# A change to a kernel

A Trainium2 kernel in raw Bass. Each change is traced through the code before it is run; then its result is given, and at the end why.

## The inputs

The reference program's inputs, by name, type and shape:

~~~text
L0_attn_x: float32 [2, 1024, 128]
L0_attn_Wq: float32 [128, 128]
L0_attn_Wk: float32 [128, 128]
L0_attn_Wv: float32 [128, 128]
L0_attn_Wo: float32 [128, 128]
L0_attn_W_down_kv: float32 [128, 32]
L0_attn_W_up_k: float32 [32, 128]
L0_attn_W_up_v: float32 [32, 128]
L0_ffn_router_w: float32 [128, 8]
L0_ffn_w1: float32 [8, 128, 512]
L0_ffn_w2: float32 [8, 512, 128]
L1_attn_attn_norm_w: float32 [128]
L1_attn_Wq: float32 [128, 1024]
L1_attn_Wk: float32 [128, 1024]
L1_attn_Wv: float32 [128, 1024]
L1_attn_Wo: float32 [1024, 128]
L1_attn_attn_out_norm_w: float32 [128]
L1_attn_mlp_norm_w: float32 [128]
L1_attn_Wgate: float32 [128, 512]
L1_attn_Wup: float32 [128, 512]
L1_attn_Wdown: float32 [512, 128]
L1_ffn_router_w: float32 [8, 128]
L1_ffn_wg: float32 [8, 128, 512]
L1_ffn_wu: float32 [8, 128, 512]
L1_ffn_wd: float32 [8, 512, 128]
~~~

## The kernel

This version passes the check below. Parts that the changes do not touch are left out, as marked.

~~~python
from contextlib import ExitStack
import numpy as np
import concourse.bass as bass
from concourse import mybir
ALU = mybir.AluOpType
ACT = mybir.ActivationFunctionType
AX = mybir.AxisListType.X
F32 = mybir.dt.float32
BF16 = mybir.dt.bfloat16
I32 = mybir.dt.int32
P = 128
B, S, D = 2, 1024, 128
T = B * S
NT = T // P
# ... lines 15 to 17 left out
GH = 4
# ... lines 19 to 23 left out
NPART = 3
# ... lines 25 to 32 left out
def load_rows(eng, dram, stack, group, half, side, a, k, loaded):
    at = (a * NPART + k) * HD
    rows = dram["parts"][side, half, (a, k)[side], group, :, :, :]
    eng.dma_start(stack[at:at + HD, half, side, :, :], rows.rearrange("h r t -> r h t")).then_inc(loaded, 16)
LOADS = 2 * NPART * NPART
def host_constants():
# ... lines 39 to 44 left out
    rest = np.where(u > 0, np.exp(2 * c * u.astype(np.float32)), 1.0).astype(np.float32)
    ident = np.eye(P, dtype=np.float32)
    before = (p[:, None] < p[None, :]).astype(np.float32)
    return {
        "c_ramp": np.ascontiguousarray(np.broadcast_to(ramp[None], (P, 2, S))),
        "c_bound": bound, "c_rest": rest, "c_ident": ident, "c_before": before,
# ... lines 51 to 60 stand in the diff
    }
def tools(nc, ctx, last=False):
    stage = nc.next_id()
    taken = []
    def zero():
        numbers = sorted(s.num for s in taken)
        begin = 0
        for n in range(1, len(numbers) + 1):
            if n == len(numbers) or numbers[n] != numbers[n - 1] + 1:
                nc.sync.sem_clear(range(numbers[begin], numbers[n - 1] + 1))
                begin = n
    if not last:
        ctx.callback(zero)
    def sb(name, shape, dt=F32):
        return ctx.enter_context(nc.sbuf_tensor(f"{name}_{stage}", shape, dt))
    def ps(name, shape, dt=F32):
        return ctx.enter_context(nc.psum_tensor(f"{name}_{stage}", shape, dt))
    def sem(name):
        taken.append(ctx.enter_context(nc.semaphore(f"{name}_{stage}")))
        return taken[-1]
# ... lines 81 to 88 left out
    def __init__(self, k, turn=0):
        self.k, self.turn = k, turn
# ... lines 91 to 93 left out
def attention(nc, mem, dram, io):
    with ExitStack() as ctx:
        sb, ps, sem = tools(nc, ctx)
        NU = SB * GH + SB // 2
        HALF = S // 2
        NA = SB * GH * 2
# ... lines 100 to 117 left out
        rest, ident, v_src, o_src = mem["rest"], mem["ident"], mem["v_src"], mem["o_src"]
# ... lines 119 to 125 left out
        spare = stack[2][:, :, :, :, :].rearrange("p a b h t -> p (a b h t)")
# ... lines 127 to 137 left out
        bank = [score[0][:, 0:HALF], score[0][:, HALF:S], score[1][:, 0:HALF], score[1][:, HALF:S],
                out_ps[:, 0:HALF], out_ps[:, HALF:S], row[:, 0, :], row[:, 1, :]]
# ... lines 140 to 149 left out
        stored = [sem(f"stored{b}") for b in range(B)]
        squared, reached, summed, judged, settled = (sem(n) for n in ("squared", "reached", "summed", "judged", "settled"))
# ... lines 152 to 178 left out
        for n, (kind, tile, h) in enumerate(units):
# ... lines 180 to 200 left out
        orders = {(begin, early): merge(begin, early) for begin in (0, EARLY) for early in (0, EARLY)}
# ... lines 202 to 718 left out
def attention_general(nc, mem, dram, io):
    with ExitStack() as ctx:
        sb, ps, sem = tools(nc, ctx)
# ... lines 722 to 725 left out
        top, neg, denom, inv = (sb(n, [P, 1]) for n in ("top", "neg", "denom", "inv"))
        score, turned_ps, out_ps = ps("score", [P, S]), ps("turned", [P, S]), ps("out", [P, HD])
        loaded, tables, set_up, scored, steps, maxed, exped, turned, t_copied, weighted, done = (
            sem(n) for n in ("loaded", "tables", "set_up", "scored", "steps", "maxed", "exped", "turned", "t_copied",
                             "weighted", "done"))
        ident, v_src, o_src = mem["ident"], mem["v_src"], mem["o_src"]
# ... lines 732 to 748 left out
        def _(sp):
            with general(sp):
                sp.dma_start(bound[:, :], io["c_bound"]).then_inc(tables, 16)
                sp.wait_ge(tables, 16)
                with sp.Fori(0, NG) as g:
                  with sp.Fori(0, GH) as h:
                    hold(sp, done, g * (GH * SB) + h * SB + 1)
                    for a in range(NPART):
                        sp.dma_start(queries[a * NPART * HD:(a + 1) * NPART * HD, :],
                                     parts[0, 0, a, g, h, :, :].unsqueeze(0).to_broadcast([NPART, HD, S])).then_inc(loaded, 16)
                        for k in range(NPART):
                            at = (a * NPART + k) * HD
# ... lines 761 to 791 left out
        def _(dve):
            def body(g, h, shift, n):
                base = n * STEPS
                def step(k, ins):
                    ins.then_inc(steps, 1)
                    hold(dve, steps, base + k)
                hold(dve, scored, n + 1)
                dve.tensor_copy(raw[:, :], score[:, :]).then_inc(steps, 1)
                def at(table):
# ... lines 801 to 815 left out
                dve.tensor_scalar(o_heads[:, g, h, (SB - 1) - shift, :], out_ps[:, :], inv[:, 0:1], None, ALU.mult).then_inc(done, 1)
            with general(dve):
# ... lines 818 to 820 left out
                dve.sem_inc(done, 1)
# ... lines 822 to 833 left out
def attention_output(nc, mem, io):
    with ExitStack() as ctx:
        sb, ps, sem = tools(nc, ctx)
# ... lines 837 to 841 left out
        stat_steps = sem("stat_steps")
        ident, o_src, x, y = mem["ident"], mem["o_src"], mem["x_tok"], mem["y"]
        block = ctx.enter_context(nc.Block())
        @block.sync
# ... lines 846 to 859 stand in the diff
            for c in range(NT // 4 + 1):
# ... lines 861 to 896 left out
def layer_norm(nc, mem):
    with ExitStack() as ctx:
        sb, ps, sem = tools(nc, ctx)
        mv = mem["mv"]
        var, std, inv = sb("var", [P, NT]), sb("std", [P, NT]), sb("inv", [P, NT])
        bank = [ps(f"norm_ps{i}", [P, 512]) for i in range(4)]
        steps, var_in, std_in, normed = sem("ln_steps"), sem("var_in"), sem("std_in"), sem("normed")
        turned, copied = sem("ln_turned"), sem("ln_copied")
        x, x_t, y, ident = mem["x_tok"], mem["x_t"], mem["y"], mem["ident"]
        block = ctx.enter_context(nc.Block())
        @block.vector
        def _(dve):
            step = Steps(dve, steps)
            dve.tensor_scalar(var[:, :], mv[:, :, 1], EPS, None, ALU.add).then_inc(var_in, 1)
            dve.wait_ge(std_in, 1)
            step(dve.reciprocal(inv[:, :], std[:, :]))
            for t in range(NT):
                dve.tensor_scalar(x[:, t, :], y[:, t, :], mv[:, t, 0:1], inv[:, t:t + 1],
                                  ALU.subtract, ALU.mult).then_inc(normed, 1)
        @block.scalar
        def _(act):
            act.wait_ge(var_in, 1)
            act.activation(std[:, :], var[:, :], ACT.Sqrt).then_inc(std_in, 1)
# ... lines 920 to 923 left out
        def _(pe):
            for t in range(NT):
                pe.wait_ge(normed, t + 1)
                last = pe.transpose(bank[t // 4][:, t % 4 * P:t % 4 * P + P], x[:, t, :], ident[:, :])
                if t % 4 == 3:
                    last.then_inc(turned, 1)
E = 8
# ... lines 931 to 962 stand in the diff
    names = expert_names(layer)
    up, down, loaded = mem["up_w"], mem["down_w"], mem[f"weights_in{layer}"]
    for j, name in enumerate(names[:-1]):
        sp.dma_start(up[:, j, :, :], io[f"L{layer}_ffn_{name}"].rearrange("e d f -> d e f")).then_inc(loaded, 16)
    sp.dma_start(down[:, :, :], io[f"L{layer}_ffn_{names[-1]}"].rearrange("e (c p) d -> p (e c) d", p=P)).then_inc(loaded, 16)
def mixture(nc, mem, io, layer, weight_name=None, out=None):
    K = 1 + layer
    cap = (C0, C1)[layer]
# ... lines 971 to 990 stand in the diff
            return sb(name, [P, NT, E], dt)
        router = mem["router0"] if layer == 0 else sb("router", [P, 32])
        before, ones, alike = sb("before", [P, P], BF16), sb("ones", [P, P], BF16), sb("alike", [P, P], BF16)
        order, starts = mem["order"], mem["starts"]
        logit_t = sb("logit_t", [P, 512])
        e_x, same, ranked, left = cube("e_x"), cube("same"), cube("ranked"), cube("left")
        pick = [cube(f"pick{k}") for k in range(K)]
        picked_b = cube("picked_b", BF16)
        place, prod = cube("place"), cube("prod")
        kept = cube("kept")
        mx, mx2, denom, inv, prob1, prob2, tie = (sb(n, [P, NT]) for n in ("mx", "mx2", "denom", "inv", "prob1", "prob2", "tie"))
        out_at = [sb(f"out_at{k}", [P, NT]) for k in range(K)]
# ... lines 1003 to 1005 left out
        at_column, at_tile = mem["v_src"][:, :, :, :].rearrange(
# ... lines 1007 to 1015 stand in the diff
        rows_out = sb("rows_out", [P, tiles_e, D])
        weight, weight_t, above = cube("weight"), sb("weight_t", [P, P]), cube("above", BF16)
# ... lines 1018 to 1038 stand in the diff
        folding = weight_folding(sb, sem, xturn_ps, [up_ps[i][0] for i in range(2)]) if layer == 0 else None
        logit_ps, turn_ps = xturn_ps[0], xturn_ps[1][:, :].rearrange("p (j c e) -> p j c e", j=4, c=4)
        place_ps = [up_ps[n][0][:, 0:NT * E].rearrange("p (t e) -> p t e", e=E) for n in range(2)]
        weight_ps, count_ps = down_ps[0][:, 0:P], down_ps[1][:, 0:4]
        bound_ps = down_ps[0][:, P:2 * P].rearrange("p (t e) -> p t e", e=E)
        owner_ps = down_ps[1][:, P:P + 2 * tiles_e].rearrange("p (k t) -> p k t", k=2)
        tables_set, stored = sem("rt_tables"), sem("rt_stored")
# ... lines 1046 to 1056 stand in the diff
            sem(n) for n in ("router_in", "logits_in", "weight_in", "weight_out", "bound_in", "bound_out"))
        above_in = sem("above_in")
        turned = sem("rt_turned")
        x, x_t, ident = mem["x_tok"], mem["x_t"], mem["ident"]
        block = ctx.enter_context(nc.Block())
        logit = turn_ps[:, :, :, 0:E].rearrange("p j c e -> p c j e")
# ... lines 1063 to 1065 left out
        def _(pe):
            pe.wait_ge(mem["route_in"], ROUTE_LOADS)
            pe.wait_ge(mem["router_set"], 1)
            if layer == 1:
                pe.transpose(bound_ps[:, 0, :], mem["router_e"][:, :], ident[0:E, 0:E]).then_inc(turned, 1)
# ... lines 1071 to 1087 left out
            if layer == 1:
                pe.wait_ge(weight_in, 1)
                pe.transpose(weight_ps[:, :], weight[:, :, :], ident[:, :]).then_inc(weight_out, 1)
# ... lines 1091 to 1094 left out
                pe.transpose(bound_ps[:, :, :], bound_t[:, :], ident[:, :]).then_inc(bound_out, 1)
# ... lines 1096 to 1105 left out
            for v in range(NV):
                if v % 8 == 0:
                    pe.wait_ge(columns_in, v // 8 + 1)
# ... lines 1109 to 1157 stand in the diff
                for t in range(NT):
                    c = t // 4
# ... lines 1160 to 1167 left out
        def _(act):
# ... lines 1169 to 1171 left out
            act.activation(e_x[:, :, :], left[:, :, :], ACT.Exp).then_inc(exped, 1)
            act.wait_ge(tiles_in, 1)
            act.activation(visitor[:, :, 1, :], at_tile[:, :, :], ACT.Copy, scale=mem["column"][:, 0:1]).then_inc(visits_in, 1)
            for n in range(E * FC):
                e, c = n // FC, n % FC
# ... lines 1177 to 1183 stand in the diff
                        act.wait_ge(h_in, n - 1)
                    act.activation(acted[:, n % 2, :], up_ps[n % 2][0][:, 0:cap], ACT.Silu).then_inc(acted_in, 1)
# ... lines 1186 to 1197 stand in the diff
            def normalise(n, to, tiles, done):
                for t in tiles:
                    act.activation(to[:, t, :], y[:, t, :], ACT.Identity, bias=shift[:, n, t:t + 1],
                                   scale=inv_n[:, n, t:t + 1]).then_inc(done, 1)
# ... lines 1202 to 1209 stand in the diff
                def copy_turned(c):
                    act.wait_ge(n_turned, c + 1)
                    act.copy(mem["h_t"][:, c * 512:(c + 1) * 512], norm_ps[c % 2][:, :]).then_inc(n_copied, 1)
                for c in range(NT // 4):
                    root(c)
                    act.wait_ge(shift_in, c + 1)
# ... lines 1216 to 1219 left out
        def wide(a):
            return a.unsqueeze(2).to_broadcast([P, NT, E])
# ... lines 1222 to 1224 left out
        def _(dve):
            step = Steps(dve, steps)
            if layer == 1:
                dve.memset(router[:, E:32], 0.0).then_inc(router_in, 1)
                dve.wait_ge(turned, 1)
                dve.tensor_copy(router[:, 0:E], bound_ps[:, 0, :]).then_inc(router_in, 1)
# ... lines 1231 to 1242 left out
            if layer == 1:
# ... lines 1244 to 1250 left out
                step(dve.reciprocal(inv[:, :], denom[:, :]))
                step(dve.tensor_tensor(prob1[:, :], prob1[:, :], inv[:, :], ALU.mult),
                     dve.tensor_tensor(prob2[:, :], prob2[:, :], inv[:, :], ALU.mult))
                step(dve.tensor_tensor(prod[:, :, :], pick[0][:, :, :], wide(prob1[:, :]), ALU.mult),
                     dve.tensor_tensor(left[:, :, :], pick[1][:, :, :], wide(prob2[:, :]), ALU.mult))
# ... lines 1256 to 1261 stand in the diff
                for n in range(BITS // 2):
                    step(dve.tensor_tensor(cand[:, :], found[:, :].to_broadcast([P, 4]), mem["bits"][:, n, :], ALU.bitwise_or))
# ... lines 1264 to 1272 left out
                dve.tensor_copy(bound_t[:, :], found[:, :].bitcast(F32).to_broadcast([P, P])).then_inc(bound_in, 1)
                dve.wait_ge(bound_out, 1)
                dve.tensor_tensor(picked_b[:, :, :], weight[:, :, :], bound_ps[:, :, :], ALU.is_equal).then_inc(cum_in, 1)
                dve.tensor_tensor(above[:, :, :], weight[:, :, :], bound_ps[:, :, :], ALU.is_gt).then_inc(above_in, 1)
# ... lines 1277 to 1279 left out
                step(dve.scalar_tensor_tensor(fit[:, :, :], place_ps[0][:, :, :], float(cap), picked_b[:, :, :], ALU.is_lt, ALU.mult))
                step(dve.tensor_tensor(picked_b[:, :, :], fit[:, :, :], above[:, :, :], ALU.add))
                dve.sem_inc(cum_in, 1)
                step(dve.scalar_tensor_tensor(kept[:, :, :], picked_b[:, :, :], -far, starts[:, 1, :, :], ALU.mult, ALU.add))
                dve.wait_ge(cum_out, 2)
# ... lines 1285 to 1298 stand in the diff
            step(dve.tensor_copy(slot_f[:, :, :], slot[:, 1:3, :]), dve.tensor_copy(slot_b[:, :], slot[:, 1, :]))
            dve.sem_inc(slots_in, 1)
            step(dve.tensor_tensor(at_tile[:, :, :], mem["place"][:, 0:tiles_e].unsqueeze(1).to_broadcast([P, NV, tiles_e]),
                                   slot_f[:, 1, :].unsqueeze(2).to_broadcast([P, NV, tiles_e]), ALU.is_equal))
            dve.sem_inc(tiles_in, 1)
            dve.tensor_tensor(visitor[:, :, 0, :], at_tile[:, :, :], mem["visit"][:, 0:NV, 0:tiles_e], ALU.mult).then_inc(visits_in, 1)
            dve.wait_ge(tables_set, 4)
            for v in range(0, NV, 8):
# ... lines 1307 to 1361 stand in the diff
                if layer == 0:
                    last = dve.tensor_scalar(var[:, 1, of], mem["mv"][:, of, 1], 1.0 + EPS, EPS * EPS, ALU.mult, ALU.add)
                last.then_inc(var_in, 1)
            def shifts(c):
                of = slice(4 * c, 4 * c + 4)
                dve.wait_ge(std_in, c + 1)
                step_y(dve.reciprocal(inv_n[:, :, of], std[:, :, of]))
# ... lines 1369 to 1375 stand in the diff
                spread(c)
            shifts(NT // 4 - 1)
            for t in range(NT - 2, NT):
                if layer == 1:
                    dve.tensor_scalar(x[:, t, :], y[:, t, :], mem["mv"][:, t, 0:1], inv_n[:, 0, t:t + 1],
                                      ALU.subtract, ALU.mult).then_inc(normed, 1)
# ... lines 1382 to 1385 left out
        def _(pool):
            pool.memset(ones[:, :], 1.0).then_inc(tables_set, 1)
            pool.tensor_copy(before[:, :], mem["before_f"][:, :]).then_inc(tables_set, 1)
# ... lines 1389 to 1410 stand in the diff
                        pool.wait_ge(raw_normed, t + 2)
                    else:
                        pool.wait_ge(raw_normed2, 2)
                    pool.tensor_tensor(mem["h_tok"][:, t:t + 2, :], mem["h_tok"][:, t:t + 2, :],
                                       w_row[:, :].unsqueeze(1).to_broadcast([P, 2, D]), ALU.mult).then_inc(weighed, 1)
# ... lines 1416 to 1432 stand in the diff
                    sp.dma_start(out.rearrange("b (t p) d -> p (b t) d", p=P)[:, 4 * c:4 * c + 4, :],
                                 x[:, 4 * c:4 * c + 4, :]).then_inc(out_stored, 16)
                sp.wait_ge(out_stored, 16 * (NT // 4))
# ... lines 1436 to 1438 left out
HC = P // 2
def rms_norm(nc, mem, io, weight):
    with ExitStack() as ctx:
        sb, ps, sem = tools(nc, ctx)
        w_row = sb("w_row", [P, D])
        square, mean, std, inv = (sb(n, [P, NT]) for n in ("square", "mean", "std", "inv"))
        bank = [ps(f"rms_ps{i}", [P, 512]) for i in range(4)]
        loaded, steps, var_in, std_in, normed, turned, copied = (
            sem(n) for n in ("rms_loaded", "rms_steps", "rms_var", "rms_std", "rms_normed", "rms_turned", "rms_copied"))
        y, h_tok, h_t, ident, mv = mem["y"], mem["h_tok"], mem["h_t"], mem["ident"], mem["mv"]
        block = ctx.enter_context(nc.Block())
        @block.sync
        def _(sp):
            sp.dma_start(w_row[:, :], io[weight].rearrange("(a d) -> a d", a=1).to_broadcast([P, D])).then_inc(loaded, 16)
            sp.wait_ge(loaded, 16)
        @block.vector
        def _(dve):
# ... lines 1456 to 1458 left out
            dve.tensor_tensor(mean[:, :], square[:, :], mv[:, :, 1], ALU.add).then_inc(var_in, 1)
            dve.wait_ge(std_in, 1)
# ... lines 1461 to 1528 left out
def linear_attention(nc, mem, io):
    with ExitStack() as ctx:
        sb, ps, sem = tools(nc, ctx)
        sums = [sb(f"sums{i}", [P, D]) for i in range(2)]
# ... lines 1533 to 1538 left out
        mean, std, inv = sb("o_mean", [P, 2, H1]), sb("o_std", [P, 2, H1]), sb("o_inv", [P, 2, H1])
# ... lines 1540 to 1556 left out
        def _(sp):
            sp.dma_start(causal[:, :], io["c_causal"]).then_inc(loaded, 16)
            sp.dma_start(mem["w_gate"][:, :], io["L1_attn_Wgate"]).then_inc(mem["mlp_in"], 16)
# ... lines 1560 to 1566 stand in the diff
            for c in range(NT // 4):
                of = slice(4 * c, 4 * c + 4)
                scale, shift = (mem[n][:, 0, of].unsqueeze(2).to_broadcast([P, 4, D]) for n in ("norm_scale", "norm_shift"))
                pool.tensor_tensor(x[:, of, :], y[:, of, :], scale, ALU.mult).then_inc(x_scaled, 1)
                pool.wait_ge(x_scaled, c + 1)
                pool.tensor_tensor(x[:, of, :], x[:, of, :], shift, ALU.add).then_inc(x_in, 1)
        @block.tensor
        def _(pe):
# ... lines 1575 to 1585 left out
            def attend(n):
                pe.wait_ge(q_copied, 2 * n + 2)
                for part in range(2):
                    at = n * P + part * HC
# ... lines 1590 to 1704 left out
def gated_mlp(nc, mem, io):
    FC = F0 // P
    with ExitStack() as ctx:
        sb, ps, sem = tools(nc, ctx)
        w_gate, w_up, w_down = mem["w_gate"], mem["w_up"], mem["w_down"]
        acted, hidden = sb("acted1", [P, 2, 512]), sb("hidden1", [P, 2, FC, 512])
        up_ps = [[ps(f"gu_ps{i}{j}", [P, 512]) for j in range(2)] for i in range(2)]
        down_ps = [ps(f"dn_ps{i}", [P, 4, D]) for i in range(2)]
        upped, acted_in, h_in, downed, added = (sem(n) for n in ("m_upped", "m_acted", "m_h", "m_downed", "m_added"))
        stat_steps = sem("stat_steps")
# ... lines 1715 to 1719 left out
        def _(pe):
            pe.wait_ge(mem["mlp_in"], 48)
            def down(b):
                pe.wait_ge(h_in, (b + 1) * FC)
                if b >= 2:
                    pe.wait_ge(added, b - 1)
                for k in range(4):
                    for c in range(FC):
                        last = pe.matmul(down_ps[b % 2][:, k, :], hidden[:, b % 2, c, k * P:(k + 1) * P], w_down[:, c, :],
                                         start=(c == 0), stop=(c == FC - 1))
                last.then_inc(downed, 1)
# ... lines 1731 to 1743 left out
        def _(act):
            for n in range(NB * FC):
                act.wait_ge(upped, n + 1)
                if n >= 2:
                    act.wait_ge(h_in, n - 1)
                act.activation(acted[:, n % 2, :], up_ps[n % 2][0][:, :], ACT.Silu).then_inc(acted_in, 1)
        @block.vector
        def _(dve):
            step = Steps(dve, stat_steps)
            dve.tensor_tensor(y[:, :, :], y[:, :, :], x[:, :, :], ALU.add).then_inc(around, 1)
            dve.wait_ge(around, 1)
            for b in range(NB + 1):
                if b < NB:
                    for c in range(FC):
                        n = b * FC + c
                        dve.wait_ge(acted_in, n + 1)
                        if b >= 2:
                            dve.wait_ge(downed, b - 1)
                        dve.tensor_tensor(hidden[:, b % 2, c, :], acted[:, n % 2, :], up_ps[n % 2][1][:, :], ALU.mult).then_inc(h_in, 1)
                if b:
                    dve.wait_ge(downed, b)
                    dve.tensor_tensor(y[:, 4 * b - 4:4 * b, :], y[:, 4 * b - 4:4 * b, :], down_ps[(b - 1) % 2][:, :, :], ALU.add).then_inc(added, 1)
                    dve.wait_ge(added, b)
                    statistics(dve, mem, step, range(4 * b - 4, 4 * b))
def two_layers(nc, io, out):
    with ExitStack() as ctx:
        sb, ps, keep = tools(nc, ctx, last=True)
# ... lines 1771 to 1789 stand in the diff
            sb, ps, sem = tools(nc, layer)
            mem.update(v_src=sb("v_src", [P, NG, SB, 32]), o_src=sb("o_src", [P, NG, SB, 32]), rest=sb("rest", [P, 2 * S - P]))
# ... lines 1792 to 1828 left out
~~~

## The check

Each version is built for the chip and then run in the instruction-level simulator with its race detector on. The run must end, and the outputs must be finite and agree with the reference within bounds. A version can fail by a data race, a semaphore race, a deadlock, NaN or inf, wrong values, a read of memory that it has not written, or a refusal by the build. The simulator fills memory that was never written with NaN and refuses most reads of bytes that still belong to an earlier tile.

## Change 1, to the kernel above

~~~diff
--- before.py
+++ after.py
@@ -51,10 +51,13 @@
         "c_causal": (p[:, None] % HC <= np.arange(HC)[None, :]).astype(np.float32),
         "c_order": np.ascontiguousarray(np.broadcast_to(np.arange(E, 0, -1, dtype=np.float32), (P, E))),
         "c_place": np.ascontiguousarray(np.broadcast_to(np.arange(P, dtype=np.float32), (P, P))),
-        "c_column": np.ascontiguousarray(p[:, None].astype(np.float32)),
-        "c_visit": np.ascontiguousarray(np.broadcast_to(np.arange(1, 2 * NT + 1, dtype=np.float32)[:, None], (P, 2 * NT, MAXT))),
+        "c_column": np.ascontiguousarray(NT * p[:, None].astype(np.float32)),
+        "c_visit": np.ascontiguousarray(np.broadcast_to(
+            np.tile(np.arange(1, NT + 1, dtype=np.float32), 2)[:, None], (P, 2 * NT, MAXT))),
+        "c_spare": (T + np.arange(MAXT)[None, :] * P + p[:, None]).astype(np.float32),
         "c_start": np.ascontiguousarray(np.broadcast_to(
-            np.arange(E, dtype=np.float32)[None, None, :] * np.array([C0, C1], np.float32)[:, None, None], (P, 2, NT, E))),
+            np.arange(E, dtype=np.float32)[None, None, :] * np.array([P * tiles_of(c) for c in (C0, C1)], np.float32)[:, None, None],
+            (P, 2, NT, E))),
         "c_same": (p[:, None] % E == p[None, :] % E).astype(np.float32),
         "c_steps": np.ascontiguousarray(np.broadcast_to(
             (np.arange(4)[None, :] << (BITS - 2 - 2 * np.arange(BITS // 2))[:, None]).astype(np.int32), (P, BITS // 2, 4))),
@@ -846,14 +849,12 @@
         def _(sp):
             sp.dma_start(wo[:, :], io["L0_attn_Wo"]).then_inc(loaded, 16)
             load_route_constants(sp, mem, io)
-            clear_tables(sp, mem, 0)
             load_expert_weights(sp, mem, io, 0)
             sp.wait_ge(loaded, 16)
             sp.wait_ge(mem["route_in"], ROUTE_LOADS)
         @block.gpsimd
         def _(pool):
             pool.memset(mem["router0"][:, E:32], 0.0).then_inc(mem["router_set"], 1)
-            pool.memset(mem["empty"][:, :, :], 0.0).then_inc(mem["empty_set"], 1)
         @block.tensor
         def _(pe):
             pe.wait_ge(loaded, 16)
@@ -931,32 +932,25 @@
 C0 = T // E
 C1 = int(1.25 * T / E)
 F0 = F1 = 512
-MAXT = E * C1 // P
+def tiles_of(cap):
+    return -(-cap // P)
+MAXT = E * tiles_of(C1)
 def route_constants(nc, mem, io, sb, sem):
     mem.update(before_f=sb("before_f", [P, P]), same_f=sb("same_f", [P, P]), order=sb("order", [P, E]),
                starts=sb("starts", [P, 2, NT, E]), place=sb("place", [P, P]), column=sb("column", [P, 1]),
                visit=sb("visit", [P, 2 * NT, MAXT]), bits=sb("bits", [P, BITS // 2, 4], I32),
-               router0=sb("router0", [P, 32]), router_e=sb("router_e", [E, D]),
-               empty=sb("empty", [P, 4, D]))
-    mem["route_in"], mem["empty_set"] = sem("route_in"), sem("empty_set")
-    mem["cleared"] = [sem(f"cleared{i}") for i in range(2)]
+               router0=sb("router0", [P, 32]), router_e=sb("router_e", [E, D]), spare=sb("spare", [P, MAXT]))
+    mem["route_in"] = sem("route_in")
     mem["router_set"] = sem("router_set")
 def load_route_constants(sp, mem, io):
     loaded = mem["route_in"]
     for name, tile in (("c_before", "before_f"), ("c_same", "same_f"), ("c_order", "order"), ("c_starts", "starts"),
-                       ("c_place", "place"), ("c_column", "column"), ("c_visit", "visit"), ("c_steps", "bits"), ("L1_ffn_router_w", "router_e")):
+                       ("c_place", "place"), ("c_column", "column"), ("c_visit", "visit"), ("c_spare", "spare"), ("c_steps", "bits"), ("L1_ffn_router_w", "router_e")):
         source = io["c_start"] if name == "c_starts" else io[name]
         sp.dma_start(mem[tile][:], source).then_inc(loaded, 16)
     sp.dma_start(mem["router0"][:, 0:E], io["L0_ffn_router_w"]).then_inc(loaded, 16)
-ROUTE_LOADS = 10 * 16
-def clear_tables(sp, mem, layer):
-    K = 1 + layer
-    sp.wait_ge(mem["empty_set"], 1)
-    for r in range(0, K * T, 4 * P):
-        sp.dma_start(mem[f"results{layer}"][r:r + 4 * P, :].rearrange("(p k) d -> p k d", k=4),
-                     mem["empty"][:, :, :]).then_inc(mem["cleared"][layer], 16)
-def clears(layer):
-    return 16 * ((1 + layer) * T // (4 * P))
+ROUTE_LOADS = 11 * 16
+AHEAD = 4
 def expert_names(layer):
     return (("w1", "w2"), ("wg", "wu", "wd"))[layer]
 def load_expert_weights(sp, mem, io, layer):
@@ -971,20 +965,10 @@
     far = float(4 * T)
     FC = F0 // P
     ups = len(expert_names(layer)) - 1
-    tiles_e = E * cap // P
-    chunks = tiles_e // 2
+    TE = tiles_of(cap)
+    tiles_e = E * TE
     NV = K * NT
-    WHOLE = 2
-    def turns_at(e):
-        if e < E:
-            begin, end = (-(-n * cap // (2 * P)) for n in (e, e + 1))
-            yield from range(begin, end)
-    def pieces(e):
-        at = e * cap
-        while at < (e + 1) * cap:
-            end = min((at // P + 1) * P, (e + 1) * cap)
-            yield at // P, at % P, at % P + end - at
-            at = end
+    filled = [min(P, cap - j * P) for j in range(TE)]
     with ExitStack() as ctx:
         sb, ps, sem = tools(nc, ctx)
         def cube(name, dt=F32):
@@ -1007,9 +991,7 @@
             "p a b c -> p (a b c)").bitcast(BF16)[:, 0:NV * P].rearrange("p (v c) -> p v c", c=P), sb("at_tile", [P, NV, tiles_e], BF16)
         visitor = sb("visitor", [P, NV, 2, tiles_e], BF16)
         owner, owner_f, vacant = sb("owner", [P, 2, tiles_e], I32), sb("owner_f", [P, tiles_e]), sb("vacant", [P, tiles_e])
-        gate = mem["gate"]
-        rows_in, rows_t = sb("rows_in", [P, tiles_e, D]), sb("rows_t", [P, E * cap])
-        got = [rows_in[:, 0:NT, :], rows_t[:, 0:NT * D].rearrange("p (t d) -> p t d", d=D)][0:K]
+        rows_in, rows_t = sb("rows_in", [P, tiles_e, D + E]), sb("rows_t", [P, E * cap])
         hidden = [tile[:, 0:FC * cap].rearrange("p (c t) -> p c t", c=FC)
                   for tile in (mem["rest"], mem["o_src"][:, :, :, :].rearrange("p a b c -> p (a b c)"))]
         acted = sb("acted", [P, 2, cap])
@@ -1018,21 +1000,21 @@
         found, cand, held = sb("found", [P, 1], I32), sb("cand", [P, 4], I32), sb("held", [P, 4])
         reach, counts = sb("reach", [P, 3, P], BF16), sb("counts", [P, 4], BF16)
         bound_t, fit = sb("bound_t", [P, P]), cube("fit", BF16)
-        got_in = [sem(f"got_in{c}") for c in range(NT // 4)]
-        summed, stat_steps = sem("summed"), sem("stat_steps")
+        sum_in = [sem(f"sum_in{c}") for c in range(NT // 4)]
+        stat_steps, share_in, share_stored, based = sem("stat_steps"), sem("share_in"), sem("share_stored"), sem("based")
         y = mem["y"]
         NN = 2 - layer
         var, std = (sb(n, [P, NN, NT]) for n in ("n_var", "n_std"))
         inv_n, shift = (mem[n][:, 0:NN, :] for n in ("norm_scale", "norm_shift"))
         warm = sb("warm", [P, 1])
-        gates_in, var_in, std_in, shift_in, normed = (sem(n) for n in ("gates_in", "n_var_in", "n_std_in", "n_shift_in", "n_normed"))
+        var_in, std_in, shift_in, normed = (sem(n) for n in ("n_var_in", "n_std_in", "n_shift_in", "n_normed"))
         if layer == 0:
             w_row = sb("w_row", [P, D])
             norm_ps = [ps(f"norm_ps{i}", [P, 512]) for i in range(2)]
             w_in, raw_normed, raw_normed2, weighed, n_turned, n_copied = (
                 sem(n) for n in ("n_w_in", "n_raw", "n_raw2", "n_weighed", "n_turned", "n_copied"))
         else:
-            scaled_in, pre_in, out_stored = sem("scaled_in"), sem("pre_in"), sem("n_stored")
+            out_stored = sem("n_stored")
         xturn_ps = [ps(f"xturn_ps{i}", [P, 512]) for i in range(2)]
         up_ps = [[ps(f"up_ps{i}{j}", [P, 512]) for j in range(ups)] for i in range(2)]
         down_ps = [ps(f"down_ps{i}", [P, 512]) for i in range(2)]
@@ -1046,11 +1028,13 @@
         slots_in, columns_in, tiles_in, visits_in, owners_out, owners_in = (
             sem(n) for n in ("slots_in", "columns_in", "tiles_in", "visits_in", "owners_out", "owners_in"))
         r_in = mem["r_in"]
-        gathered = [16 * (1 + (layer and t < E * C0 // P)) for t in range(tiles_e)]
+        gathered = [16 * (1 + (layer and t < E * tiles_of(C0))) for t in range(tiles_e)]
         xturned, t_copied, upped, h_in, downed, out_in = (sem(n) for n in ("xturned", "t_copied", "upped", "h_in", "downed", "out_in"))
         acted_in = sem("acted_in")
         w_up, w_down, results = mem["up_w"], mem["down_w"], mem[f"results{layer}"]
         rows = mem[f"rows{layer}"]
+        rows_p, results_p = (a.rearrange("(p t) d -> p t d", t=NT) for a in (rows[:, :], results[0:T, :]))
+        share = weight if layer else prod
         routed, steps, exp_in, exped = (sem(n) for n in ("rt_routed", "rt_steps", "rt_exp_in", "rt_exped"))
         cum_in, cum_out, count_in, count_out = (sem(n) for n in ("cum_in", "cum_out", "count_in", "count_out"))
         router_in, logits_in, weight_in, weight_out, bound_in, bound_out = (
@@ -1109,49 +1093,45 @@
                 last = pe.matmul(down_ps[1][:, P:P + 2 * tiles_e], at_column[:, v, :], visitor[:, v, :, :],
                                  start=(v == 0), stop=(v == NV - 1))
             last.then_inc(owners_out, 1)
-            def turn(c):
-                if c >= 2:
-                    pe.wait_ge(t_copied, c - 1)
-                for k in range(2):
-                    pe.wait_ge(r_in[2 * c + k], gathered[2 * c + k])
-                    last = pe.transpose(xturn_ps[c % 2][:, k * P:(k + 1) * P], rows_in[:, 2 * c + k, :], ident[:, :])
-                last.then_inc(xturned, 1)
+            def turn(e, j):
+                if j == 0 and e >= 2:
+                    pe.wait_ge(t_copied, e - 1)
+                tile, n = e * TE + j, filled[j]
+                pe.wait_ge(r_in[tile], gathered[tile])
+                last = pe.transpose(xturn_ps[e % 2][:, j * P:j * P + n], rows_in[0:n, tile, 0:D], ident[0:n, 0:n])
+                if j == TE - 1:
+                    last.then_inc(xturned, 1)
             def up(e, c):
                 n = e * FC + c
                 if c == 0:
-                    pe.wait_ge(t_copied, -(-(e + 1) * cap // (2 * P)))
+                    pe.wait_ge(t_copied, e + 1)
                 if n >= 2:
                     pe.wait_ge(h_in, n - 1)
                 for j in range(ups):
                     last = pe.matmul(up_ps[n % 2][j][:, 0:cap], w_up[:, j, e, c * P:(c + 1) * P],
                                      rows_t[:, e * cap:(e + 1) * cap], start=True, stop=True)
                 last.then_inc(upped, 1)
-            def down(e, k):
-                found = list(pieces(e))
-                if k < len(found):
-                    tile, a, b = found[k]
-                    at = tile * P + a - e * cap
-                    if k == 0:
-                        pe.wait_ge(h_in, (e + 1) * FC)
-                        if e >= 2:
-                            pe.wait_ge(out_in, e - 1)
-                    for c in range(FC):
-                        last = pe.matmul(down_ps[e % 2][a:b, k * P:(k + 1) * P], hidden[e % 2][:, c, at:at + b - a],
-                                         w_down[:, e * FC + c, :], start=(c == 0), stop=(c == FC - 1))
-                    if k == len(found) - 1:
-                        last.then_inc(downed, 1)
-            for c in turns_at(0):
-                turn(c)
+            def down(e, j):
+                if j == 0:
+                    pe.wait_ge(h_in, (e + 1) * FC)
+                tile, at, n = e * TE + j, j * P, filled[j]
+                if tile >= 2:
+                    pe.wait_ge(out_in, tile - 1)
+                for c in range(FC):
+                    last = pe.matmul(down_ps[tile % 2][0:n, 0:P], hidden[e % 2][:, c, at:at + n],
+                                     w_down[:, e * FC + c, :], start=(c == 0), stop=(c == FC - 1))
+                last.then_inc(downed, 1)
+            for j in range(TE):
+                turn(0, j)
             pe.wait_ge(mem[f"weights_in{layer}"], (ups + 1) * 16)
             for e in range(E + 1):
-                ahead = list(turns_at(e + 1))
                 for c in range(FC):
                     if e < E:
                         up(e, c)
-                    if e and c:
+                    if e and 0 < c <= TE:
                         down(e - 1, c - 1)
-                    if c and ahead:
-                        turn(ahead.pop(0))
+                    if e + 1 < E and c < TE:
+                        turn(e + 1, c)
             if folding:
                 fold_weights_products(pe, mem, folding)
             if layer == 0:
@@ -1177,7 +1157,7 @@
                 act.wait_ge(upped, n + 1)
                 if layer == 0:
                     if c == 0 and e >= 2:
-                        act.wait_ge(downed, e - 1)
+                        act.wait_ge(downed, (e - 1) * TE)
                     act.activation(hidden[e % 2][:, c, :], up_ps[n % 2][0][:, 0:cap], ACT.Gelu_apprx_tanh).then_inc(h_in, 1)
                 else:
                     if n >= 2:
@@ -1186,12 +1166,6 @@
             if folding:
                 fold_weights_copies(act, mem, folding)
             act.activation(warm[:, :], mem["column"][:, :], ACT.Sqrt)
-            def scale_second(c):
-                act.wait_ge(gates_in, K)
-                act.wait_ge(got_in[c], K * 16)
-                for t in range(4 * c, 4 * c + 4):
-                    last = act.activation(got[1][:, t, :], got[1][:, t, :], ACT.Copy, scale=gate[:, 1, t:t + 1])
-                last.then_inc(scaled_in, 1)
             def root(c):
                 act.wait_ge(var_in, c + 1)
                 act.activation(std[:, :, 4 * c:4 * c + 4], var[:, :, 4 * c:4 * c + 4], ACT.Sqrt).then_inc(std_in, 1)
@@ -1202,8 +1176,6 @@
             if layer == 1:
                 for c in range(NT // 4):
                     root(c)
-                    if c < WHOLE:
-                        scale_second(WHOLE + c)
                     act.wait_ge(shift_in, c + 1)
                     normalise(0, x, range(4 * c, 4 * c + (4 if c < NT // 4 - 1 else 2)), normed)
             else:
@@ -1256,6 +1228,7 @@
                 step(dve.tensor_tensor(weight[:, :, :], prod[:, :, :], left[:, :, :], ALU.add))
                 step(dve.scalar_tensor_tensor(weight[:, :, :], same[:, :, :], -1.0, weight[:, :, :], ALU.add, ALU.add))
                 dve.sem_inc(weight_in, 1)
+                dve.sem_inc(share_in, 1)
                 step(dve.memset(found[:, :], 0), dve.memset(counts[:, 0:1], float(P)))
                 dve.wait_ge(weight_out, 1)
                 step(dve.tensor_copy(weight_t[:, :], weight_ps[:, :]))
@@ -1285,14 +1258,14 @@
                 step(dve.tensor_tensor(place[:, :, :], kept[:, :, :], place_ps[1][:, :, :], ALU.add))
             else:
                 dve.tensor_copy(picked_b[:, :, :], pick[0][:, :, :]).then_inc(cum_in, 1)
-                step(dve.tensor_tensor(prob1[:, :], mx[:, :], inv[:, :], ALU.mult))
+                dve.tensor_tensor(share[:, :, :], e_x[:, :, :], wide(inv[:, :]), ALU.mult).then_inc(share_in, 1)
                 dve.wait_ge(cum_out, 1)
                 step(dve.tensor_scalar(kept[:, :, :], place_ps[0][:, :, :], float(cap), -far, ALU.is_lt, ALU.mult),
                      dve.tensor_tensor(place[:, :, :], place_ps[0][:, :, :], starts[:, 0, :, :], ALU.add))
                 step(dve.tensor_tensor(place[:, :, :], place[:, :, :], kept[:, :, :], ALU.add))
             for k in range(K):
-                step(dve.tensor_tensor(prod[:, :, :], pick[k][:, :, :], place[:, :, :], ALU.mult))
-                step(dve.tensor_reduce(out_at[k][:, :], prod[:, :, :], AX, ALU.add))
+                step(dve.tensor_tensor(ranked[:, :, :], pick[k][:, :, :], place[:, :, :], ALU.mult))
+                step(dve.tensor_reduce(out_at[k][:, :], ranked[:, :, :], AX, ALU.add))
                 step(dve.tensor_scalar(slot[:, 0, k * NT:(k + 1) * NT], out_at[k][:, :], far, None, ALU.add))
             step(dve.tensor_scalar(slot[:, 1, :], slot[:, 0, :], P - 1, None, ALU.bitwise_and),
                  dve.tensor_scalar(slot[:, 2, :], slot[:, 0, :], 7, None, ALU.arith_shift_right))
@@ -1307,55 +1280,42 @@
                 dve.tensor_tensor(at_column[:, v:v + 8, :], place_b[:, :].unsqueeze(1).to_broadcast([P, 8, P]),
                                   slot_b[:, v:v + 8].unsqueeze(2).to_broadcast([P, 8, P]), ALU.is_equal).then_inc(columns_in, 1)
             dve.wait_ge(owners_out, 1)
-            step(dve.tensor_scalar(vacant[:, :], owner_ps[:, 0, :], 0.0, float(P) + far, ALU.is_equal, ALU.mult),
-                 dve.tensor_scalar(owner_f[:, :], owner_ps[:, 0, :], float(P), -float(P), ALU.mult, ALU.add))
-            step(dve.tensor_tensor(vacant[:, :], vacant[:, :], owner_ps[:, 1, :], ALU.add))
+            step(dve.scalar_tensor_tensor(vacant[:, :], owner_ps[:, 0, :], 0.0, mem["spare"][:, 0:tiles_e], ALU.is_equal, ALU.mult),
+                 dve.tensor_scalar(owner_f[:, :], owner_ps[:, 0, :], 0.0, -1.0, ALU.is_gt, ALU.mult))
+            step(dve.tensor_tensor(vacant[:, :], vacant[:, :], owner_ps[:, 1, :], ALU.add),
+                 dve.tensor_tensor(owner_f[:, :], owner_f[:, :], owner_ps[:, 0, :], ALU.add))
             step(dve.tensor_tensor(owner[:, 0, :], owner_f[:, :], vacant[:, :], ALU.add))
             dve.tensor_scalar(owner[:, 1, :], owner[:, 0, :], T - 1, None, ALU.bitwise_and).then_inc(owners_in, 1)
-            for k in range(K):
-                dve.scalar_tensor_tensor(gate[:, k, :], out_at[k][:, :], 0.0, (prob1, prob2)[k][:, :], ALU.is_lt, ALU.mult
-                                         ).then_inc(gates_in, 1)
-            def turned_rows(c):
-                dve.wait_ge(xturned, c + 1)
-                dve.tensor_copy(rows_t[:, 2 * c * P:(2 * c + 2) * P], xturn_ps[c % 2][:, 0:2 * P]).then_inc(t_copied, 1)
+            def turned_rows(e):
+                dve.wait_ge(xturned, e + 1)
+                dve.tensor_copy(rows_t[:, e * cap:(e + 1) * cap], xturn_ps[e % 2][:, 0:cap]).then_inc(t_copied, 1)
             def gates(e, c):
                 n = e * FC + c
                 dve.wait_ge(acted_in, n + 1)
                 if c == 0 and e >= 2:
-                    dve.wait_ge(downed, e - 1)
+                    dve.wait_ge(downed, (e - 1) * TE)
                 dve.tensor_tensor(hidden[e % 2][:, c, :], acted[:, n % 2, :], up_ps[n % 2][1][:, 0:cap],
                                   ALU.mult).then_inc(h_in, 1)
-            def results_out(e):
-                dve.wait_ge(downed, e + 1)
-                for k, (tile, a, b) in enumerate(pieces(e)):
-                    last = dve.tensor_copy(rows_out[a:b, tile, :], down_ps[e % 2][a:b, k * P:(k + 1) * P])
-                last.then_inc(out_in, 1)
-            for c in turns_at(0):
-                turned_rows(c)
+            def results_out(e, j):
+                tile, n = e * TE + j, filled[j]
+                dve.wait_ge(r_in[tile], gathered[tile])
+                dve.wait_ge(downed, tile + 1)
+                dve.tensor_scalar(rows_out[0:n, tile, :], down_ps[tile % 2][0:n, 0:P], rows_in[0:n, tile, D + e:D + e + 1],
+                                  None, ALU.mult).then_inc(out_in, 1)
+            turned_rows(0)
             for e in range(E + 1):
-                ahead = list(turns_at(e + 1))
                 for c in range(FC):
                     if e < E and layer == 1:
                         gates(e, c)
-                    if c and ahead:
-                        turned_rows(ahead.pop(0))
+                    if e and 1 < c <= TE:
+                        results_out(e - 1, c - 2)
+                    if e + 1 < E and c == TE - 1:
+                        turned_rows(e + 1)
                 if e:
-                    results_out(e - 1)
+                    results_out(e - 1, TE - 1)
             if folding:
                 scale_output_weights(dve, mem, folding)
             step_y = Steps(dve, stat_steps)
-            def sums(c):
-                dve.wait_ge(got_in[c], K * 16)
-                dve.wait_ge(gates_in, K)
-                of = range(4 * c, 4 * c + 4)
-                if layer == 1 and c >= WHOLE:
-                    dve.wait_ge(pre_in, c - WHOLE + 1)
-                    step_y(*[dve.scalar_tensor_tensor(y[:, t, :], got[0][:, t, :], gate[:, 0, t:t + 1], y[:, t, :],
-                                                      ALU.mult, ALU.add) for t in of])
-                    return
-                for k in range(K):
-                    step_y(*[dve.scalar_tensor_tensor(y[:, t, :], got[k][:, t, :], gate[:, k, t:t + 1],
-                                                      (x, y)[k][:, t, :], ALU.mult, ALU.add) for t in of])
             def spread(c):
                 of = slice(4 * c, 4 * c + 4)
                 last = dve.tensor_scalar(var[:, 0, of], mem["mv"][:, of, 1], EPS, None, ALU.add)
@@ -1369,7 +1329,7 @@
                 dve.scalar_tensor_tensor(shift[:, :, of], mem["mv"][:, of, 0].unsqueeze(1).to_broadcast([P, NN, 4]), -1.0,
                                          inv_n[:, :, of], ALU.mult, ALU.mult).then_inc(shift_in, 1)
             for c in range(NT // 4):
-                sums(c)
+                dve.wait_ge(sum_in[c], 16)
                 if c:
                     shifts(c - 1)
                 statistics(dve, mem, step_y, range(4 * c, 4 * c + 4))
@@ -1389,22 +1349,29 @@
             pool.tensor_copy(alike[:, :], mem["same_f"][:, :]).then_inc(tables_set, 1)
             pool.tensor_copy(place_b[:, :], mem["place"][:, :]).then_inc(tables_set, 1)
             pool.wait_ge(stored, 16 * (NT // 4))
+            pool.wait_ge(share_stored, 16)
             pool.wait_ge(owners_in, 1)
-            for t in range(tiles_e):
-                pool.indirect_dma_start(rows_in[:, t, :], None, rows[:, :],
-                                        bass.IndirectOffsetOnAxis(owner[:, 1, t:t + 1], 0)).then_inc(r_in[t], 16)
-            pool.wait_ge(mem["cleared"][layer], clears(layer))
-            for t in range(tiles_e):
-                pool.wait_ge(out_in, ((t + 1) * P - 1) // cap + 1)
-                pool.indirect_dma_start(results[:, :], bass.IndirectOffsetOnAxis(owner[:, 0, t:t + 1], 0),
-                                        rows_out[:, t, :], None, bounds_check=K * T - 1, oob_is_err=False
-                                        ).then_inc(mem[f"returned{layer}"], 16)
-            if layer == 1:
-                for c in range(WHOLE, NT // 4):
-                    of = slice(4 * c, 4 * c + 4)
-                    pool.wait_ge(scaled_in, c - WHOLE + 1)
-                    pool.tensor_tensor(y[:, of, :], x[:, of, :], got[1][:, of, :], ALU.add).then_inc(pre_in, 1)
-            else:
+            def gathers(e):
+                for j, n in enumerate(filled):
+                    t = e * TE + j
+                    pool.indirect_dma_start(rows_in[0:n, t, :], None, rows[:, :],
+                                            bass.IndirectOffsetOnAxis(owner[0:n, 1, t:t + 1], 0)).then_inc(r_in[t], 16)
+            def sends(e):
+                if layer and e:
+                    pool.wait_ge(mem[f"returned{layer}"], 16 * TE * e)
+                for j, n in enumerate(filled):
+                    t = e * TE + j
+                    pool.wait_ge(out_in, t + 1)
+                    pool.indirect_dma_start(results[:, :], bass.IndirectOffsetOnAxis(owner[0:n, 0, t:t + 1], 0),
+                                            rows_out[0:n, t, :], None, compute_op=ALU.add).then_inc(mem[f"returned{layer}"], 16)
+            for e in range(AHEAD):
+                gathers(e)
+            pool.wait_ge(based, 16 * (NT // 4))
+            for e in range(E):
+                if e + AHEAD < E:
+                    gathers(e + AHEAD)
+                sends(e)
+            if layer == 0:
                 pool.wait_ge(w_in, 16)
                 for t in range(0, NT, 2):
                     if t < NT - 2:
@@ -1416,17 +1383,20 @@
         @block.sync
         def _(sp):
             for c in range(NT // 4):
-                sp.dma_start(rows[4 * c * P:(4 * c + 4) * P, :].rearrange("(t p) d -> p t d", p=P),
-                             x[:, 4 * c:4 * c + 4, :]).then_inc(stored, 16)
+                sp.dma_start(rows_p[:, 4 * c:4 * c + 4, 0:D], x[:, 4 * c:4 * c + 4, :]).then_inc(stored, 16)
+            for c in range(NT // 4):
+                sp.dma_start(results_p[:, 4 * c:4 * c + 4, :], x[:, 4 * c:4 * c + 4, :]).then_inc(based, 16)
+            sp.wait_ge(share_in, 1)
+            sp.dma_start(rows_p[:, :, D:D + E], share[:, :, :]).then_inc(share_stored, 16)
             if layer == 0:
                 sp.dma_start(w_row[:, :], io[weight_name].rearrange("(a d) -> a d", a=1).to_broadcast([P, D])).then_inc(w_in, 16)
                 load_linear_weights(sp, mem, io)
             sp.wait_ge(stored, 16 * (NT // 4))
+            sp.wait_ge(share_stored, 16)
+            sp.wait_ge(based, 16 * (NT // 4))
             sp.wait_ge(mem[f"returned{layer}"], 16 * tiles_e)
             for c in range(NT // 4):
-                for k in range(K):
-                    sent = results[k * T + 4 * c * P:k * T + (4 * c + 4) * P, :]
-                    sp.dma_start(got[k][:, 4 * c:4 * c + 4, :], sent.rearrange("(t p) d -> p t d", p=P)).then_inc(got_in[c], 16)
+                sp.dma_start(y[:, 4 * c:4 * c + 4, :], results_p[:, 4 * c:4 * c + 4, :]).then_inc(sum_in[c], 16)
             if layer == 1:
                 for c in range(NT // 4):
                     sp.wait_ge(normed, 4 * c + 4)
@@ -1560,7 +1530,6 @@
             sp.dma_start(mem["w_up"][:, :], io["L1_attn_Wup"]).then_inc(mem["mlp_in"], 16)
             sp.dma_start(mem["w_down"][:, :, :], io["L1_attn_Wdown"].rearrange("(c p) d -> p c d", p=P)).then_inc(mem["mlp_in"], 16)
             load_expert_weights(sp, mem, io, 1)
-            clear_tables(sp, mem, 1)
             sp.wait_ge(loaded, 16)
         @block.gpsimd
         def _(pool):
@@ -1771,19 +1740,19 @@
         sem = keep
         mem = {
             "x_tok": sb("x_tok", [P, NT, D]), "x_t": sb("x_t", [P, T]), "ident": sb("ident", [P, P]),
-            "y": sb("y", [P, NT, D]), "gate": sb("gate", [P, 2, NT]),
+            "y": sb("y", [P, NT, D]),
             "clamps": sb("clamps", [1, 1], I32),
-            "rows0": nc.dram_tensor("rows0", (T, D), F32, kind="Internal").ap(),
-            "rows1": nc.dram_tensor("rows1", (T, D), F32, kind="Internal").ap(),
-            "results0": nc.dram_tensor("results0", (T, D), F32, kind="Internal").ap(),
-            "results1": nc.dram_tensor("results1", (2 * T, D), F32, kind="Internal").ap(),
+            "rows0": nc.dram_tensor("rows0", (T, D + E), F32, kind="Internal").ap(),
+            "rows1": nc.dram_tensor("rows1", (T, D + E), F32, kind="Internal").ap(),
+            "results0": nc.dram_tensor("results0", (T + E * tiles_of(C0) * P, D), F32, kind="Internal").ap(),
+            "results1": nc.dram_tensor("results1", (T + E * tiles_of(C1) * P, D), F32, kind="Internal").ap(),
         }
         for i in range(2):
             mem[f"returned{i}"] = sem(f"returned{i}")
         dram = {"parts": nc.dram_tensor("parts_dram", (2, 2, NPART, NG, GH, HD, S), BF16, kind="Internal").ap()}
         for i in range(2):
             mem[f"weights_in{i}"] = sem(f"weights_in{i}")
-        mem["r_in"] = [sem(f"r_in{t}") for t in range(E * C1 // P)]
+        mem["r_in"] = [sem(f"r_in{t}") for t in range(MAXT)]
         mem["linear_in"], mem["mlp_in"] = sem("linear_in"), sem("mlp_in")
         mem.update(stats=sb("stats", [P, NT, 6]), mv=sb("mv", [P, NT, 2]))
         with ExitStack() as layer:
~~~

### Trace

1. The main hunks in order.
 - Constants: `c_column` becomes 16p, `c_visit` repeats 1..16, `c_spare` is new, `c_start` steps by padded expert size.
 - Attention output: `clear_tables` and the `empty` memset go.
 - Route constants: `MAXT` 20 to 24, `spare` in, `empty`, `empty_set`, `cleared` out, `ROUTE_LOADS` 176.
 - Mixture setup: `rows_in` has D+E columns; `sum_in`, `share_in`, `share_stored`, `based` are new; `gate`, `got` and their semaphores go.
 - PE: `turn`, `up`, `down` count tiles per expert on `xturn_ps`, `down_ps`.
 - ACT: waits use `(e - 1) * TE`; `scale_second` goes.
 - DVE: `share`, `ranked`, the owner arithmetic, `turned_rows`, `results_out`; `sums` goes.
 - Pool: `gathers`, accumulating `sends`.
 - SP: stores of `rows_p`, `results_p`, `share`, load of `y`.
 - `two_layers`: DRAM shapes, 24 `r_in`.

2. Numbers: T=2048, NT=16, C0=256, C1=320. Layer 0 has TE=2, 16 tiles, `filled`=[128,128]. Layer 1 has TE=3, 24 tiles, `filled`=[128,128,64]. Route loads: ten listed names plus `router0` give 11, matching `ROUTE_LOADS = 11 * 16`. `spare` arrives before its reader, since SP of the attention-output block waits `route_in`.

3. Are token numbers still right? A filled slot gets `owner_ps[:, 0]` = t+1 and `owner_ps[:, 1]` = 16p. `owner_f` is -1 + (t+1), so the owner is 16p+t, which is the row of `"(p t) d -> p t d"` with t=NT. In bf16, 16p with p at most 127 needs seven significant bits and is exact. For layer 1, v=16+t also reads t+1 through `np.tile`. This closes on both layers.

4. Vacant slots: `owner_ps[:, 0]` is 0, so `vacant` is `spare` = 2048+128·tile+p and `owner_f` is 0. The gather uses `T - 1` as mask and stays in 0..2047. The scatter reaches at most 2048+3071=5119; `results1` has 5120 rows, and `results0` has 4096 for a highest index of 4095. No index is out of bounds, and no spare row repeats.

5. Slots in layer 1: starts are 384e and rank is below 320, so the third tile uses columns 0..63, equal to `filled[2]`. Rejected choices carry at least `far`=8192, whose tile number is at least 64 and matches none of 0..23. Closed.

6. Weights: in layer 1, `weight` is the probability where picked and -1 elsewhere; a filled slot of expert e reads column `D + e`, a picked entry. Layer 0 writes `share` = e_x·inv. The lines that define `mx` and layer 0's `inv` are left out, so equality with the old `mx*inv` rests on them. Could `prod` be overwritten while SP reads it? The slot loop now writes `ranked`; no later printed write of `prod` remains. `weight` is only read after `share_in`.

7. PE banks: `turn(e,0)` waits `t_copied` at e-1, covering expert e-2 on the same bank. Layer 1 writes columns up to 320 of 512. `down` of tile n waits `out_in` at n-1, so tile n-2 has left the bank. The Trainium skill's PSUM page warns about same-bank access; here DVE reads only after `downed` reaches tile+1, and the next writer of that bank waits. The 64-row transpose has matching `ident[0:n, 0:n]`, and its output is 128 by 64.

8. Deadlock, layer 1? At e=0 PE does up(0,2), turn(1,2), up(0,3); DVE does gates(0,2), then `turned_rows(1)` needing `xturned` 2, already issued. At e=1, c=3, PE `down(0,2)` needs `out_in` 1; DVE reaches `results_out(0,0)` after gates(1,2), which needs only up(1,2). Then `turned_rows(2)` needs turn(2,2), issued before up(1,3). gates(2,0) needs `downed` 3, already issued. At e=8 `down(7,2)` is tile 23 and needs `out_in` 22, made by `results_out(7,0)` at c=2 after `down(7,0)`.

9. Layer 0: `turned_rows(e+1)` comes at c=1 after turn(e+1,1). `down(1,0)` is tile 2 and needs `out_in` 1, made at e=1, c=2. ACT at e=2 needs `downed` 2, made at e=1. The last tile 15 needs `out_in` 14, made at e=7. No cycle.

10. Semaphores: in layer 1, `gathered` is 32 for tiles below 16 and 16 for 16..23, exactly what layer 0 left plus one. `returned1` is awaited at 48e only after 3e sends were issued, so partial counts cannot meet it. `based` and `stored` are awaited at their full 64. Each `sum_in` has a single DMA. Pool's `based` wait follows SP issues that precede `share_in`, so no circle forms.

11. DRAM hazards: `sends` adds into rows written by `based`, awaited by Pool. The Trainium skill's DMA page warns that overlapping accumulates lose data. One token appears once per expert, and `returned` separates experts in layer 1; in layer 0 each token has one expert. The final loads follow `returned` at 16·tiles_e. ACT or DVE writes of `x` follow `sum_in`, which follows SP's wait on `based`.

12. What does the accumulate read in spare rows? `results_p` covers only `results[0:T, :]`, while the vacant rows lie from 2048 up and nothing writes them first. `compute_op=ALU.add` reads its destination, so each used spare row is NaN plus a finite value. The former `bounds_check` dropped such slots. Layer 0 offers exactly 2048 slots for 2048 tokens, so any imbalance leaves vacancies. Does the NaN propagate? Loads take only `results_p`, rows 0..2047, and gathers read `rows`, so it never reaches `y`. Whether the simulator objects to the accumulate itself is not settled by any printed line.

13. Legality: accumulate on a DMA belongs to the GpSimd queue by the Trainium skill's DMA page, and `sends` is issued there with fp32 on both sides. The scalar operand `[n,1]` is fp32 in SBUF. `scalar_tensor_tensor` has one PSUM input and one SBUF input. Layer 1 grows by roughly 4 KiB per partition; the total cannot be formed.

14. Index maps, bank reuse, counts and waits agree. The riskiest access is the accumulate into unwritten spare rows; its values are isolated by `results[0:T, :]`. The forecast is a pass, with NaN on the way in layer 0's first sends as the main alternative.

Verdict before the run: it passes the check (chance of passing: 62 in 100).

### Result

The version passed the check.

## Why change 1 passed

A near version failed with a data race:

~~~text
PsumBankConflict: PSUM bank conflict (core 0): DVE READ(down_ps0_11803) and the earlier PE WRITE(down_ps0_11803) both use PSUM bank 6, partitions 0-31, and nothing orders them: the earlier instruction is PE instruction #7201 and engine DVE is only synchronized with PE instructions through #7196.
Prior Instruction I-11891 :  PE Matmult out=[dt.float32@down_ps0_11803_set+128:[[512, 128], [1, 128]]] in=[dt.float32@down_w_50_set+384:[[4096, 128], [1, 128]], dt.float32@rest_50_set+896:[[1920, 128], [1, 128]]] start_tensor_calc=False stop_tensor_calc=True tile_size=(128, 128) tile_position=(0, 0)  update:S[downed_11803]++1
[cut]
~~~

From that version to this one:

~~~diff
--- before.py
+++ after.py
@@ -1115,9 +1115,9 @@
                 if j == 0:
                     pe.wait_ge(h_in, (e + 1) * FC)
-                    if e >= 2:
-                        pe.wait_ge(out_in, (e - 1) * TE)
-                at, n = j * P, filled[j]
+                tile, at, n = e * TE + j, j * P, filled[j]
+                if tile >= 2:
+                    pe.wait_ge(out_in, tile - 1)
                 for c in range(FC):
-                    last = pe.matmul(down_ps[e % 2][0:n, at:at + P], hidden[e % 2][:, c, at:at + n],
+                    last = pe.matmul(down_ps[tile % 2][0:n, 0:P], hidden[e % 2][:, c, at:at + n],
                                      w_down[:, e * FC + c, :], start=(c == 0), stop=(c == FC - 1))
                 last.then_inc(downed, 1)
@@ -1301,5 +1301,5 @@
                 dve.wait_ge(r_in[tile], gathered[tile])
                 dve.wait_ge(downed, tile + 1)
-                dve.tensor_scalar(rows_out[0:n, tile, :], down_ps[e % 2][0:n, j * P:(j + 1) * P], rows_in[0:n, tile, D + e:D + e + 1],
+                dve.tensor_scalar(rows_out[0:n, tile, :], down_ps[tile % 2][0:n, 0:P], rows_in[0:n, tile, D + e:D + e + 1],
                                   None, ALU.mult).then_inc(out_in, 1)
             turned_rows(0)
~~~

The easiest place to break is PE writing one tile of an expert while DVE still reads the tile before it. `downed` now counts tiles, so `dve.wait_ge(downed, tile + 1)` releases that read before the expert's later tiles are computed.

The near version kept the expert's tiles in one bank: PE wrote `down_ps[e % 2][0:n, at:at + P]`, and its `out_in` wait stood only under `j == 0`. The message names the PE write at `down_ps0_11803_set+128`, with `rest_50_set+896`. In layer 0 that fits 3·256+128, so j=1 and c=3 of an even expert. The DVE read carries no address in the print; it is likely the first tile's columns 0 to 127. The columns differ, but the bank and partitions 0-31 are shared, and DVE was synchronized only through PE #7196, before #7201.

The rule is in the message, and the Trainium skill's PSUM page agrees: two engines must be kept apart by bank and quadrant, not by address.

This version writes `down_ps[tile % 2][0:n, 0:P]`, so neighbouring tiles use different banks. `pe.wait_ge(out_in, tile - 1)` guarantees that tile - 2, the bank's last user, was read. Layer 1's third tile returns to the first tile's bank, and tile 2 waits for `out_in` 1.

The trace in hindsight. The forecast was right. Step 7 decided it, since `out_in` at n-1 covers the read of tile n-2; steps 8 and 9 showed that this wait closes no cycle.

One phrase is loose. Step 8 says gates(1,2) "needs only up(1,2)": ACT's Silu stands between them, and its `act.wait_ge(h_in, n - 1)` asks for `h_in` 5 at n=6. PE's up(1,2) waits for the same count, which DVE made at gates(1,0), so nothing is added and the conclusion stands.

Step 14 called the spare rows the riskiest access; the near run failed at the bank reuse instead. Step 12 left open whether the simulator objects to accumulating into unwritten rows; the pass settles that for the checker in this run, and nothing about the chip. Step 6 rested on left-out lines for `mx` and `inv`, and step 13 formed no space total; the build accepted the kernel.

To carry over. When a completion semaphore is changed from one count per group to one per tile, check that the reader released by each count shares no PSUM bank and quadrant with the writer's next tile, or that the writer waits for that read before its next tile, and that the writer waits for the last read before it returns to a bank.
